# A change to a kernel

A Trainium2 kernel in raw Bass. Each change is traced through the code before it is run; then its result is given, and at the end why.

## The inputs

From the reference program:

~~~python
kernel_name = 'mk_macaron_d1_jaxref_r2_6da5e8'
~~~

The reference program's inputs, by name, type and shape:

~~~text
L0_attn_x: float32 [8, 1024, 512]
L0_attn_Wq: float32 [512, 512]
L0_attn_bq: float32 [512]
L0_attn_Wk: float32 [512, 512]
L0_attn_bk: float32 [512]
L0_attn_Wv: float32 [512, 512]
L0_attn_bv: float32 [512]
L0_attn_Wo: float32 [512, 512]
L0_attn_bo: float32 [512]
L0_ffn_w_router: float32 [512, 32]
L0_ffn_w_gate: float32 [32, 512, 512]
L0_ffn_w_up: float32 [32, 512, 512]
L0_ffn_w_down: float32 [32, 512, 512]
~~~

## The kernel

This version passes the check below. Parts that the changes do not touch are left out, as marked.

~~~python
import concourse.bass as bass
from concourse import mybir
from contextlib import ExitStack
F32 = mybir.dt.float32
F32R = mybir.dt.float32r
BF16 = mybir.dt.bfloat16
I32 = mybir.dt.int32
U32 = mybir.dt.uint32
ALU = mybir.AluOpType
ACT = mybir.ActivationFunctionType
AX = mybir.AxisListType
P = 128
B, L, D = 8, 1024, 512
T = B * L
NH, HD = 16, 32
# ... lines 16 to 18 left out
CW = 4 * (-(-C // (4 * CT)))
# ... lines 20 to 23 left out
TJ = 4
# ... lines 25 to 28 left out
def past(count):
    return max(count, 0) if isinstance(count, int) else count
# ... lines 31 to 47 left out
    def pair(i, more=True):
        body(i, 0, (i, 1), (i + 1, 0) if more else None)
        body(i, 1, (i + 1, 0) if more else None, (i + 1, 1) if more else None)
# ... lines 51 to 55 left out
    def pair(i, left=2):
        rs = [(i + k // 2, k % 2) if k // 2 <= left else None for k in range(6)]
        body(i, 0, rs[0:5])
        body(i, 1, rs[1:6])
# ... lines 60 to 64 left out
def rounds_by(depth, eng, n, body):
    assert n % depth == 0 and n >= 2 * depth
    for b in range(depth):
        body(0, b, depth)
    with eng.Fori(1, n // depth - 1) as i:
        for b in range(depth):
            body(i, b, depth)
    for b in range(depth):
        body(n // depth - 1, b, depth - 1 - b)
class Chain:
    def __init__(self, sem, steps):
        self.sem, self.steps = sem, steps
# ... lines 77 to 84 left out
class Space:
    def __init__(self, nc, name):
        self.nc, self.name, self.ctx, self.sems = nc, name, ExitStack(), []
    def sb(self, name, shape, dt=F32):
        return self.ctx.enter_context(self.nc.sbuf_tensor(f"{self.name}_{name}", shape, dt))
    def ps(self, name, shape, dt=F32):
        return self.ctx.enter_context(self.nc.psum_tensor(f"{self.name}_{name}", shape, dt))
    def bank(self, name, n):
        return self.ps(name, [P, BANK])[:, 0:n]
    def sem(self, name):
        self.sems.append(self.ctx.enter_context(self.nc.semaphore(f"{self.name}_{name}")))
        return self.sems[-1]
    def pair(self, make, name, *a):
        return [make(f"{name}_{i}", *a) for i in range(2)]
# ... lines 99 to 114 left out
def route(nc, name, moved, x_in, wr, cst, xn_out, table, y_zero, slot_out, gate_out, attn=None):
    S = Space(nc, name)
    sb, ps, sem = S.sb, S.ps, S.sem
    with S.ctx:
# ... lines 119 to 121 left out
        ones = sb("ones", [P, P], BF16)
# ... lines 123 to 149 left out
        seen = sb("seen", [P, E])
# ... lines 151 to 157 left out
        s_memset = sem("s_memset")
# ... lines 159 to 172 left out
        s_exp = sem("s_exp")
# ... lines 174 to 213 left out
        def _(sp):
# ... lines 215 to 250 left out
            def step(i, par, ahead):
                if attn and ahead[4]:
                    load_ao(*ahead[4])
                    load_inv(*ahead[4])
                if attn and ahead[1]:
                    store_xn(*ahead[1])
                if ahead[3]:
                    load(*ahead[3])
                if ahead[2]:
                    (store_x2 if attn else store_xn)(*ahead[2])
# ... lines 261 to 287 left out
        def _(pool):
# ... lines 289 to 311 left out
            def step(i, par, ahead):
                if attn and ahead[3]:
                    divide(*ahead[3])
                if after_first(i, par):
                    scatter(2 * i + par - 1, 1 - par)
                if attn and ahead[3]:
                    lo_ao(*ahead[3])
# ... lines 319 to 328 left out
        def _(act):
# ... lines 330 to 340 left out
            def exps(i, par):
                r = 2 * i + par
                act.wait_ge(s_shifted, r + 1)
                act.wait_ge(pick.sem, pick.steps * r)
                nc.scalar.activation(ex[:, :, :], shifted[:, :, :], ACT.Exp).then_inc(s_exp, 1)
# ... lines 346 to 357 left out
            def step(i, par, ahead):
                if after_first(i, par):
                    meta(2 * i + par - 1, 1 - par)
                exps(i, par)
                if ahead[1]:
                    copies(*ahead[1], (0, 1))
                if attn and ahead[3]:
                    hi_ao(*ahead[3])
                if ahead[2] and not attn:
                    norm(*ahead[2])
                if ahead[1]:
                    copies(*ahead[1], (2, 3))
                if ahead[2] and attn:
                    norm(*ahead[2])
# ... lines 372 to 384 left out
        def _(dve):
# ... lines 386 to 487 left out
            def step(i, par, ahead):
# ... lines 489 to 516 left out
        def _(pe):
# ... lines 518 to 522 left out
            def project(i, par, j):
# ... lines 524 to 527 left out
                for k in range(KD):
                    last = matmul3(nc, op[j][:, :], [a[:, k, j * P:(j + 1) * P] for a in ao[par]],
                                   [w[:, k, :] for w in wo], k == 0, k == KD - 1)
                last.then_inc(s_op, 1)
            def turn(i, par, j):
# ... lines 533 to 535 left out
                for k in range(KD):
                    last = nc.tensor.transpose(tp[j % 2][:, k, :], xn[par][:, j, k * P:(k + 1) * P], ident[:, :])
                last.then_inc(s_tp, 1)
            def products(i, par, j):
                r = 2 * i + par
                pe.wait_ge(s_xnT, TJ * r + j + 1)
                pe.wait_ge(s_shifted, r)
                pe.wait_ge(s_top, 2 * TJ * r)
                for k in range(KD):
                    last = nc.tensor.matmul(logits[:, j, :], xnT[j % 2][:, k, :], wr_sb[:, k, :],
                                            start=k == 0, stop=k == KD - 1)
                last.then_inc(s_logits, 1)
            def positions(i, par):
# ... lines 549 to 552 left out
                for j in range(TJ):
# ... lines 554 to 556 left out
                    last = nc.tensor.matmul(posp[:, j, :], ones[:, :], run[:, :], start=False, stop=True)
                last.then_inc(s_pos, 1)
            def step(i, par, ahead):
                for j in range(TJ + 1):
                    if attn and ahead[2] and j < TJ:
                        project(*ahead[2], j)
                    if ahead[1] and j < TJ:
                        turn(*ahead[1], j)
                    if j == (1 if attn else 0):
                        positions(i, par)
                    if ahead[1] and j > 0:
                        products(*ahead[1], j - 1)
# ... lines 569 to 578 left out
def experts(nc, name, moved, xn, table, wg, wu, wd, cst, y_out):
    S = Space(nc, name)
    sb, ps, sem = S.sb, S.ps, S.sem
    with S.ctx:
# ... lines 583 to 625 left out
        def _(sp):
# ... lines 627 to 636 left out
            def step(i, par, nxt, far):
                if far:
                    load_idx(*far)
                    load_raw(sp, *far)
                store(i, par)
# ... lines 642 to 649 left out
        def _(pool):
# ... lines 651 to 673 left out
        def _(act):
# ... lines 675 to 684 left out
            def step(i, par, nxt, far):
                e = 2 * i + par
                for f in range(KF):
                    n = KF * e + f
                    act.wait_ge(s_gu, n + 1)
                    act.wait_ge(s_af, past(n - 1))
                    nc.scalar.activation(sg[f % 2][:, :], gp[f % 2][:, :], ACT.Silu).then_inc(s_sg, 1)
                    if nxt and f < 2:
                        hi_weight(act, f, *nxt)
                if nxt:
                    hi_x(*nxt, 0)
                    hi_x(*nxt, 1)
                for c in range(CT):
                    store_y(i, par, c)
                    if nxt and c + 2 < KD:
                        hi_x(*nxt, c + 2)
                if nxt:
                    hi_weight(act, 2, *nxt)
# ... lines 703 to 708 left out
        def _(dve):
            def lo_x(i, par):
                e = 2 * i + par
                for k in range(KD):
                    dve.wait_ge(s_xh, KD * e + k + 1)
                    nc.vector.tensor_tensor(out=xT[1][:, k, :], in0=tp[k % 2][:, :],
                                            in1=xT[0][:, k, :].bitcast(F32), op=ALU.subtract).then_inc(s_xl, 1)
            def step(i, par, nxt, far):
                e = 2 * i + par
                for f in range(KF):
                    n = KF * e + f
                    dve.wait_ge(s_sg, n + 1)
                    dve.wait_ge(s_al, past(n - 1))
                    nc.vector.tensor_tensor(out=af[f % 2][:, :], in0=up[f % 2][:, :], in1=sg[f % 2][:, :],
                                            op=ALU.mult).then_inc(s_af, 1)
                    dve.wait_ge(s_af, n + 1)
                    dve.wait_ge(s_y, CT * e)
                    nc.vector.tensor_copy(aT[0][:, f, :], af[f % 2][:, :]).then_inc(s_ah, 1)
                    dve.wait_ge(s_ah, n + 1)
                    nc.vector.tensor_tensor(out=aT[1][:, f, :], in0=af[f % 2][:, :],
                                            in1=aT[0][:, f, :].bitcast(F32), op=ALU.subtract).then_inc(s_al, 1)
                    if nxt and f < 2:
                        lo_weight(dve, f, *nxt)
                if nxt:
                    lo_x(*nxt)
                    lo_weight(dve, 2, *nxt)
# ... lines 735 to 739 left out
        def _(pe):
            pe.wait_ge(s_const, 16)
            def turn(i, par, k):
                e = 2 * i + par
                pe.wait_ge(s_xg[par], 16 * CT * (i + 1))
                pe.wait_ge(s_xl, past(KD * e + k - 1))
                for c in range(CT):
                    last = nc.tensor.transpose(tp[k % 2][:, c * CW:(c + 1) * CW],
                                               xg[par][:, c, k * P:(k + 1) * P],
                                               ident[0:CW, 0:CW])
                last.then_inc(s_tp, 1)
            def gate_up(i, par):
                e = 2 * i + par
                pe.wait_ge(s_lo, 3 * e + 2)
                for f in range(KF):
                    n = KF * e + f
                    pe.wait_ge(s_af, past(n - 1))
                    for w, out in ((0, gp), (1, up)):
                        for k in range(KD):
                            if f == 0 and w == 0:
                                pe.wait_ge(s_xl, KD * e + k + 1)
                            last = matmul3(nc, out[f % 2][:, :],
                                           [s[:, k, f * P:(f + 1) * P] for s in split[w][par]],
                                           [s[:, k, :] for s in xT], k == 0, k == KD - 1)
                    last.then_inc(s_gu, 1)
            def down(i, par, c):
# ... lines 766 to 769 left out
                pe.wait_ge(s_yc, past(n - 1))
                for f in range(KF):
                    if c == 0:
                        pe.wait_ge(s_al, KF * e + f + 1)
                    last = matmul3(nc, yp[c % 2][:, :],
                                   [a[:, f, c * CW:(c + 1) * CW] for a in aT],
                                   [s[:, f, :] for s in split[2][par]], f == 0, f == KF - 1)
                last.then_inc(s_y, 1)
            def step(i, par, nxt, far):
                if nxt:
                    turn(*nxt, 0)
                    turn(*nxt, 1)
                for c in range(CT):
                    down(i, par, c)
                    if nxt and c + 2 < KD:
                        turn(*nxt, c + 2)
                if nxt:
                    gate_up(*nxt)
# ... lines 788 to 790 left out
            rounds_ahead(pe, E, step)
def qkv(nc, name, moved, x_in, xn_in, y, slot_in, gate_in, wT, bias, cst, x_out, q_out, k_out, v_out):
    S = Space(nc, name)
    sb, ps, sem = S.sb, S.ps, S.sem
    NB = 4
    with S.ctx:
        ident = sb("ident", [P, P])
        eps = sb("eps", [P, 1])
        cos = sb("cos", [P, L])
        sin = sb("sin", [P, L])
# ... lines 801 to 815 left out
        xT = [S.pair(sb, f"xT{par}", [P, KD, GROUP], F32R) for par in range(2)]
        qb = [sb(f"qb{t}", [P, GROUP]) for t in range(NB)]
        qs = [sb(f"qs{t}", [P, GROUP]) for t in range(NB)]
# ... lines 819 to 825 stand in the diff
        s_const = sem("s_const")
        s_wraw = [sem(f"s_wraw{m}") for m in range(3)]
        s_wh = sem("s_wh")
        s_w = sem("s_w")
        s_memset = sem("s_memset")
# ... lines 831 to 854 left out
        s_v = sem("s_v")
# ... lines 856 to 859 left out
        SWAP = [(d + HD // 2) % HD for d in range(HD)]
# ... lines 861 to 865 left out
        def _(sp):
            for dst, src in ((ident, cst["ident"]), (cos, cst["cos"]), (sin, cst["sin"])):
                sp.dma_start(dst[:, :], src).then_inc(s_const, 16)
# ... lines 869 to 871 left out
            def load(i, par):
# ... lines 873 to 875 left out
                sp.wait_ge(s_yg, past(16 * TJ * (r - 1)))
                sp.wait_ge(s_x1, past(TJ * (r - 1)))
# ... lines 878 to 880 left out
                sp.wait_ge(s_xa, past(TJ * (r - 1)))
# ... lines 882 to 888 left out
            def store_q(i, par, t):
# ... lines 890 to 892 left out
                for part, s in ((0, qh), (1, ql)):
                    sp.dma_start(out[part, bass.ds(i, 1), h0:h0 + P, par * GROUP:(par + 1) * GROUP].rearrange(
                        "o d q -> (o d) q"), s[t % NB][:, :].bitcast(F32)).then_inc(s_q_stored[t % NB], 16)
            def store_v(i, par, j):
                sp.wait_ge(s_v, TJ * (2 * i + par) + j + 1)
                sp.dma_start(v_out[bass.ds(i, 1), :, par * GROUP + j * P:par * GROUP + (j + 1) * P, :].rearrange(
# ... lines 899 to 908 left out
            def step(i, par, nxt, far):
                if far:
                    load(*far)
                for turn in range(NQ + TJ):
                    if far and turn == 0:
                        load_xn(*far)
                    if nxt and turn == 2:
                        store_x(*nxt)
                    if 2 <= turn < NQ + 2:
                        store_q(i, par, turn - 2)
                    if turn >= NQ:
                        store_v(i, par, turn - NQ)
            rounds_ahead(sp, NG, step)
# ... lines 922 to 924 left out
                sp.wait_ge(s_q_stored[t], 32 * NG * NQ // NB)
            for j in range(TJ):
                sp.wait_ge(s_v_stored[j], 16 * NG)
# ... lines 928 to 935 stand in the diff
                pool.wait_ge(*met)
                pool.wait_ge(s_meta[par], 32 * (i + 1))
                pool.wait_ge(s_x1, TJ * r)
                for j in range(TJ):
                    nc.gpsimd.indirect_dma_start(
                        out=yg[:, j, :], out_offset=None, in_=y,
                        in_offset=bass.IndirectOffsetOnAxis(ap=slot[par][:, j:j + 1], axis=0),
                        bounds_check=NOSLOT, oob_is_err=False).then_inc(s_yg, 16)
            def turn(i, par, t):
                n = NQ * (2 * i + par) + t
                pool.wait_ge(s_qb, n + 1)
                pool.wait_ge(s_ql, past(n - NB + 1))
# ... lines 948 to 952 left out
            def step(i, par, nxt, far):
                for t in range(NQ):
                    turn(i, par, t)
                if far:
                    gather(*far)
            pool.wait_ge(s_const, 96)
            gather(0, 0)
            gather(0, 1)
# ... lines 961 to 967 stand in the diff
                nc.scalar.activation(w[m][0][:, :, :], wraw[m][:, :, :], ACT.Copy).then_inc(s_wh, 1)
            def norm(i, par):
                r = 2 * i + par
                act.wait_ge(s_mv, TJ * (r + 1))
                nc.scalar.activation(std[:, :], mv[:, :, 1], ACT.Sqrt, bias=eps[:, 0:1]).then_inc(s_std, 1)
            def hi_x(i, par, j):
                n = TJ * (2 * i + par) + j
                act.wait_ge(s_tp, n + 1)
                act.wait_ge(s_vp, past(TJ * (2 * i + par - 1)))
                nc.scalar.activation(xT[par][0][:, :, j * P:(j + 1) * P], tp[j % 2][:, :, :],
                                     ACT.Copy).then_inc(s_xh, 1)
            def copy_q(i, par, t):
                n = NQ * (2 * i + par) + t
                act.wait_ge(s_pp, n + 1)
                act.wait_ge(s_qc, past(2 * (n - NB + 1)))
                nc.scalar.activation(qb[t % NB][:, :], pp[t % NB][:, :], ACT.Identity,
                                     bias=bqk[t // KD][:, t % KD:t % KD + 1]).then_inc(s_qb, 1)
            def hi_q(i, par, t):
# ... lines 986 to 988 left out
                nc.scalar.activation(qh[t % NB][:, :], qc[t % NB][:, :], ACT.Copy).then_inc(s_qh, 1)
            def step(i, par, nxt, far):
                for t in range(NQ):
                    if nxt and t >= 5:
                        hi_x(*nxt, t - 5)
                    copy_q(i, par, t)
                    if t >= 2:
                        hi_q(i, par, t - 2)
                    if nxt and t == 2:
                        norm(*nxt)
                if nxt:
                    hi_x(*nxt, 3)
                hi_q(i, par, NQ - 2)
                hi_q(i, par, NQ - 1)
            norm(0, 0)
            for j in range(TJ):
                hi_x(0, 0, j)
            rounds_ahead(act, NG, step)
# ... lines 1007 to 1013 stand in the diff
                                        op=ALU.subtract).then_inc(s_w, 1)
            def half(i, par):
                r = 2 * i + par
                dve.wait_ge(s_x[par], 16 * (i + 1))
                dve.wait_ge(s_xn_in, 16 * (r + 1))
                nc.vector.scalar_tensor_tensor(x[par][:, :, :].rearrange("p j n -> p (j n)"),
                                               xn[:, :, :].rearrange("p j n -> p (j n)"), 0.5,
                                               x[par][:, :, :].rearrange("p j n -> p (j n)"),
                                               ALU.mult, ALU.add).then_inc(s_half, 1)
            def add_y(i, par, js):
# ... lines 1024 to 1027 left out
                for j in js:
                    nc.vector.scalar_tensor_tensor(x[par][:, j, :], yg[:, j, :], gateh[par][:, j:j + 1],
                                                   x[par][:, j, :], ALU.mult, ALU.add).then_inc(s_x1, 1)
                for j in js:
                    dve.wait_ge(s_x1, TJ * r + j + 1)
                    dve.wait_ge(s_mv, past(TJ * r + j - 1))
# ... lines 1034 to 1041 left out
            def normalise(i, par):
# ... lines 1043 to 1048 left out
                for j in range(TJ):
                    nc.vector.tensor_scalar(xa[:, j, :], x[par][:, j, :], mv[:, j, 0:1], rstd[:, j:j + 1],
                                            ALU.subtract, ALU.mult).then_inc(s_xa, 1)
            def lo_x(i, par, j):
                n = TJ * (2 * i + par) + j
                dve.wait_ge(s_xh, n + 1)
                nc.vector.tensor_tensor(out=xT[par][1][:, :, j * P:(j + 1) * P], in0=tp[j % 2][:, :, :],
                                        in1=xT[par][0][:, :, j * P:(j + 1) * P].bitcast(F32),
                                        op=ALU.subtract).then_inc(s_xl, 1)
            def swap(i, par, t):
# ... lines 1059 to 1062 left out
                dve.wait_ge(s_rot, past(n - NB + 1))
                nc.vector.stream_shuffle(qs[t % NB][:, :], qb[t % NB][:, :], SWAP).then_inc(s_qs, 1)
            def rotate(i, par, t):
                n = NQ * (2 * i + par) + t
                dve.wait_ge(s_qc, 2 * (n + 1))
                nc.vector.tensor_tensor(out=qc[t % NB][:, :], in0=qc[t % NB][:, :], in1=qs[t % NB][:, :],
                                        op=ALU.add).then_inc(s_rot, 1)
            def lo_q(i, par, t):
                r = 2 * i + par
                dve.wait_ge(s_qh, NQ * r + t + 1)
                dve.wait_ge(s_q_stored[t % NB], 32 * (NQ // NB * r + t // NB))
                nc.vector.tensor_tensor(out=ql[t % NB][:, :], in0=qc[t % NB][:, :], in1=qh[t % NB][:, :].bitcast(F32),
                                        op=ALU.subtract).then_inc(s_ql, 1)
            def copy_v(i, par, j):
# ... lines 1077 to 1083 stand in the diff
                for t in range(NQ + TJ):
                    if nxt and t == 3:
                        normalise(*nxt)
# ... lines 1087 to 1110 left out
            rounds_ahead(dve, NG, step)
        @block.tensor
        def _(pe):
            pe.wait_ge(s_const, 96)
            pe.wait_ge(s_w, 3)
            def turn(i, par, j):
                n = TJ * (2 * i + par) + j
                pe.wait_ge(s_xa, n + 1)
                pe.wait_ge(s_xl, past(n - 1))
                for k in range(KD):
                    last = nc.tensor.transpose(tp[j % 2][:, k, :], xa[:, j, k * P:(k + 1) * P], ident[:, :])
                last.then_inc(s_tp, 1)
            def project(i, par, t):
                n = NQ * (2 * i + par) + t
                pe.wait_ge(s_qb, past(n - NB + 1))
                m, c = t // KD, t % KD
                for k in range(KD):
                    last = matmul3(nc, pp[t % NB][:, :], [s[:, k, c * P:(c + 1) * P] for s in w[m]],
                                   [s[:, k, :] for s in xT[par]], k == 0, k == KD - 1)
                last.then_inc(s_pp, 1)
            def values(i, par, j):
                n = TJ * (2 * i + par) + j
                pe.wait_ge(s_v, past(n - 1))
                for k in range(KD):
                    last = matmul3(nc, vp[j % 2][:, :], [s[:, k, j * P:(j + 1) * P] for s in xT[par]],
                                   [s[:, k, :] for s in w[2]], k == 0, k == KD - 1)
                last.then_inc(s_vp, 1)
            def step(i, par, nxt, far):
                r = 2 * i + par
                pe.wait_ge(s_xl, TJ * (r + 1))
                for t in range(NQ):
                    project(i, par, t)
                    if nxt and t >= 4:
                        turn(*nxt, t - 4)
                for j in range(TJ):
                    values(i, par, j)
            for j in range(TJ):
                turn(0, 0, j)
            rounds_ahead(pe, NG, step)
def attention(nc, name, q_in, k_in, v_in, cst, ao_out, sum_out):
    S = Space(nc, name)
    sb, ps, sem = S.sb, S.ps, S.sem
    NP = B * NH // 2
# ... lines 1154 to 1179 stand in the diff
        s_in = [sem(f"s_in{b}") for b in range(DEPTH)]
        s_mx = sem("s_mx")
        s_max = sem("s_max")
        s_big = sem("s_big")
# ... lines 1184 to 1199 stand in the diff
        def _(sp):
# ... lines 1201 to 1223 stand in the diff
                if not isinstance(i, int) or i + b > 0:
                    store(DEPTH * i + b - 1, (b + 1) % 2)
            load(0, 0)
            load(0, 1)
            rounds_by(DEPTH, sp, NP, step)
# ... lines 1229 to 1296 stand in the diff
            maxima(0, 0)
            rounds_by(DEPTH, dve, NP, step)
# ... lines 1299 to 1380 stand in the diff
    with S.ctx:
        x = S.pair(sb, "x", [P, TJ, D])
        xn = S.pair(sb, "xn", [P, TJ, D])
# ... lines 1384 to 1394 left out
        def rows(ap, i, par):
            return tiles(ap[bass.ds((2 * i + par) * GROUP, GROUP), :])
        def meta(ap, i, par):
            return ap[bass.ds(2 * i + par, 1), :, :].rearrange("o p j -> (o p) j")
        @block.sync
        def _(sp):
            def load(i, par):
                work_out(sp, TJ * (2 * i + par - 1))
                if not isinstance(i, int):
                    sp.wait_ge(*met)
                sp.wait_ge(s_x3, past(TJ * (2 * i + par - 1)))
# ... lines 1406 to 1412 left out
        def _(pool):
            def gather(i, par):
# ... lines 1415 to 1417 left out
                pool.wait_ge(s_x3, past(TJ * (2 * i + par - 1)))
                for j in range(TJ):
                    nc.gpsimd.indirect_dma_start(
                        out=yg[par][:, j, :], out_offset=None, in_=y,
                        in_offset=bass.IndirectOffsetOnAxis(ap=slot[par][:, j:j + 1], axis=0),
# ... lines 1423 to 1425 left out
        def _(dve):
            def add(i, par):
                r = 2 * i + par
                dve.wait_ge(s_x[par], 32 * (i + 1))
                flat = x[par][:, :, :].rearrange("p j n -> p (j n)")
                nc.vector.scalar_tensor_tensor(flat, xn[par][:, :, :].rearrange("p j n -> p (j n)"), 0.5, flat,
                                               ALU.mult, ALU.add).then_inc(s_half, 1)
                dve.wait_ge(s_half, r + 1)
                dve.wait_ge(s_yg[par], 16 * TJ * (i + 1))
                for j in range(TJ):
                    nc.vector.scalar_tensor_tensor(x[par][:, j, :], yg[par][:, j, :], gateh[par][:, j:j + 1],
                                                   x[par][:, j, :], ALU.mult, ALU.add).then_inc(s_x3, 1)
            rounds(dve, NG, add)
        @block.scalar
        def _(act):
# ... lines 1441 to 1446 left out
def macaron(nc, x, wq, bq, wk, bk, wv, bv, wo, bo, w_router, w_gate, w_up, w_down,
            c_ident, c_tri, c_iota, c_tok, c_cos, c_sin, out):
    cst = {"ident": c_ident, "tri": c_tri, "iota": c_iota, "tok": c_tok, "cos": c_cos, "sin": c_sin}
    def dram(name, shape, dt=F32):
        return nc.dram_tensor(name, shape, dt, kind="Internal").ap()
    xn = [dram(f"xn{n}", [T + 1, D]) for n in range(2)]
    table = [dram(f"table{n}", [NOSLOT, 1], I32) for n in range(2)]
    y = [dram(f"y{n}", [NOSLOT + 1, D]) for n in range(2)]
    slot = [dram(f"slot{n}", [NG, P, TJ], I32) for n in range(2)]
    gate = [dram(f"gate{n}", [NG, P, TJ]) for n in range(2)]
    x1 = dram("x1", [T, D])
# ... lines 1458 to 1464 stand in the diff
    def by_row(ap):
        return ap.rearrange("b d q -> (b d) q")
    moved = {n: [nc.alloc_semaphore(name=f"{n}_moved_{par}") for par in range(2)]
# ... lines 1468 to 1477 left out
def constants(np):
    inv = (np.float32(1.0) / np.float32(10000.0) ** (np.arange(0, HD, 2, dtype=np.float32) / np.float32(HD))).astype(np.float32)
    angle = np.arange(L, dtype=np.float32)[None, :] * np.tile(inv, 2 * P // HD)[:, None]
    sign = np.where(np.arange(P) % HD < HD // 2, np.float32(-1.0), np.float32(1.0))[:, None]
# ... lines 1482 to 1516 left out
~~~

## The check

Each version is built for the chip and then run in the instruction-level simulator with its race detector on. The run must end, and the outputs must be finite and agree with the reference within bounds. A version can fail by a data race, a semaphore race, a deadlock, NaN or inf, wrong values, a read of memory that it has not written, or a refusal by the build. The simulator fills memory that was never written with NaN and refuses most reads of bytes that still belong to an earlier tile.

## Change 1, to the kernel above

~~~diff
--- before.py
+++ after.py
@@ -819,7 +819,7 @@
         qc = [sb(f"qc{t}", [P, GROUP]) for t in range(NB)]
         qh = [sb(f"qh{t}", [P, GROUP], F32R) for t in range(NB)]
         ql = [sb(f"ql{t}", [P, GROUP], F32R) for t in range(NB)]
-        v = [sb(f"v{j}", [P, NH, 2 * HD]) for j in range(TJ)]
+        v = [sb(f"v{j}", [P, NH, HD]) for j in range(TJ)]
         tp = S.pair(ps, "tp", [P, KD, P])
         pp = [ps(f"pp{t}", [P, GROUP]) for t in range(NB)]
         vp = S.pair(ps, "vp", [P, D])
@@ -928,8 +928,6 @@
         @block.gpsimd
         def _(pool):
             nc.gpsimd.memset(eps[:, :], EPS).then_inc(s_memset, 1)
-            for b in range(TJ):
-                nc.gpsimd.memset(v[b][:, :, HD:2 * HD], 1.0).then_inc(s_memset, 1)
             def gather(i, par):
                 r = 2 * i + par
                 work_out(pool, 32 * (i + 1), TJ * r)
@@ -961,7 +959,7 @@
             rounds_ahead(pool, NG, step)
         @block.scalar
         def _(act):
-            act.wait_ge(s_memset, 1 + TJ)
+            act.wait_ge(s_memset, 1)
             act.wait_ge(s_const, 96)
             for m in range(3):
                 act.wait_ge(s_wraw[m], 16)
@@ -1007,7 +1005,7 @@
         @block.vector
         def _(dve):
             dve.wait_ge(s_const, 96)
-            dve.wait_ge(s_memset, 1 + TJ)
+            dve.wait_ge(s_memset, 1)
             for m in range(3):
                 dve.wait_ge(s_wh, m + 1)
                 nc.vector.tensor_tensor(out=w[m][1][:, :, :], in0=wraw[m][:, :, :], in1=w[m][0][:, :, :].bitcast(F32),
@@ -1077,7 +1075,7 @@
                 n = TJ * (2 * i + par) + j
                 dve.wait_ge(s_vp, n + 1)
                 dve.wait_ge(s_v_stored[j], 16 * (2 * i + par))
-                nc.vector.tensor_tensor(out=v[j][:, :, 0:HD],
+                nc.vector.tensor_tensor(out=v[j][:, :, :],
                                         in0=vp[j % 2][:, :].rearrange("p (h d) -> p h d", h=NH),
                                         in1=bv[:, :].rearrange("p (h d) -> p h d", h=NH), op=ALU.add).then_inc(s_v, 1)
             def step(i, par, nxt, far):
@@ -1154,26 +1152,33 @@
     KT = L // P
     HALF = L // 2
     SCALE = 1.0 / float(HD) ** 0.5
-    NM = 2 * KT * 2
-    MAXES = 5 * [(1, 1, 2, 1)] + [(1, 1, 0, 0), (0, 0, 0, 0), (0, 1, 2, 2)]
-    FIRST = sum(MAXES[-1])
-    assert sum(map(sum, MAXES)) == NM
+    NM = 2 * KT
+    CH = 4 * KT
+    NG2 = KT // 2
     DEPTH = 4
-    assert sum(map(sum, MAXES)) == NM
+    RING = 4
+    ROUGH = ((1, 1, 1), (1, 0, 1), (1, 1, 1), (1, 0, 1), (1, 1, 1), (0, 0, 0), (0, 0, 1), (1, 0, 1))
+    TURN = KT - 2
+    FIRST = sum(map(sum, ROUGH[TURN:]))
+    assert sum(map(sum, ROUGH)) == NM
     with S.ctx:
         ident = sb("ident", [P, P])
         identb = sb("identb", [P, P], BF16)
+        ones = sb("ones", [P, HD])
         qst = [sb(f"q{b}", [P, 2, L], F32R) for b in range(DEPTH)]
         kst = [sb(f"k{b}", [P, 2, L], F32R) for b in range(DEPTH)]
-        v = [sb(f"v{b}", [P, KT, 2, 2 * HD]) for b in range(DEPTH)]
-        pr = [S.pair(sb, f"p{h}", [P, L]) for h in range(2)]
-        halves = [sb(f"halves{h}", [P, KT, 2]) for h in range(2)]
-        big = [sb(f"big{h}", [P, KT]) for h in range(2)]
-        parts = [sb(f"parts{h}", [P, KT, HD], BF16) for h in range(2)]
-        o = S.pair(sb, "o", [P, L])
-        st = [ps(f"st{h}", [P, L]) for h in range(2)]
-        mx = ps("mx", [P, L])
-        op = ps("op", [P, L])
+        v = [sb(f"v{b}", [P, KT, 2, HD]) for b in range(DEPTH)]
+        pr = [[sb(f"p{h}_{t}", [P, L]) for t in range(RING)] for h in range(2)]
+        pairsum = [S.pair(sb, f"pairsum{h}", [P, L]) for h in range(2)]
+        halves = sb("halves", [P, KT, 2, 2])
+        big = sb("big", [P, 2, KT])
+        parts = sb("parts", [P, 2, KT, HD], BF16)
+        o = S.pair(sb, "o", [P, HALF])
+        z = S.pair(sb, "z", [P, HALF])
+        st = S.pair(ps, "st", [P, HALF])
+        mx = S.pair(ps, "mx", [P, 2, HALF])
+        op = ps("op", [P, HALF])
+        zp = ps("zp", [P, HALF])
         s_const = sem("s_const")
         s_memset = sem("s_memset")
         s_identb = sem("s_identb")
@@ -1184,16 +1189,20 @@
         s_mhi = sem("s_mhi")
         s_mlo = sem("s_mlo")
         s_row = sem("s_row")
-        s_rowq0 = sem("s_rowq0")
-        s_rowq1 = sem("s_rowq1")
-        s_st = [sem(f"s_st{h}") for h in range(2)]
-        s_exp = [sem(f"s_exp{h}") for h in range(2)]
-        s_pv = sem("s_pv")
+        s_rowq = [sem(f"s_rowq{h}") for h in range(2)]
+        s_st = sem("s_st")
+        s_exp = sem("s_exp")
+        s_add = sem("s_add")
+        s_v = sem("s_v")
+        s_z = sem("s_z")
         s_o = sem("s_o")
+        s_zo = sem("s_zo")
         s_o_stored = S.pair(sem, "s_o_stored")
+        s_z_stored = S.pair(sem, "s_z_stored")
         block = S.block()
         N_OUT = 4
-        N_IN = 6 + 1
+        N_IN = 3 + 5 + 1
+        KBLK = ((0, 1, 0), (1, 0, 0))
         def ahead(i, b, k):
             return i + (b + k) // DEPTH, (b + k) % DEPTH
         @block.sync
@@ -1201,23 +1210,31 @@
             sp.dma_start(ident[:, :], cst["ident"]).then_inc(s_const, 16)
             def load(i, b):
                 p = DEPTH * i + b
+                sp.wait_ge(s_st, past(CH * (p - DEPTH + 1)))
+                src = (bass.ds(p * (2 * HD), 2 * HD), slice(None))
+                for blk, part in enumerate((0, 0, 1)):
+                    sp.dma_start(qst[b][blk * HD:(blk + 1) * HD, :, :].bitcast(F32),
+                                 q_in[part, src[0], :].rearrange("(h d) q -> d h q", h=2)).then_inc(s_in[b], 16)
+                sp.dma_start(kst[b][2 * HD:3 * HD, :, :].bitcast(F32),
+                             k_in[0, src[0], :].rearrange("(h d) q -> d h q", h=2)).then_inc(s_in[b], 16)
                 for h in range(2):
-                    sp.wait_ge(s_st[h], past(KT * (p - DEPTH + 1)))
-                for blk, (qp, kp) in enumerate(((0, 0), (0, 1), (1, 0))):
-                    for dst, src, part in ((qst, q_in, qp), (kst, k_in, kp)):
-                        sp.dma_start(dst[b][blk * HD:(blk + 1) * HD, :, :].bitcast(F32),
-                                     src[part, bass.ds(p * (2 * HD), 2 * HD), :].rearrange(
-                                         "(h d) q -> d h q", h=2)).then_inc(s_in[b], 16)
-                sp.wait_ge(s_pv, past(KT * (p - DEPTH + 1)))
+                    for blk in range(2):
+                        sp.dma_start(kst[b][blk * HD:(blk + 1) * HD, h, :].bitcast(F32),
+                                     k_in[KBLK[h][blk], bass.ds(p * (2 * HD) + h * HD, HD), :]).then_inc(s_in[b], 16)
+                sp.wait_ge(s_v, past(KT * (p - DEPTH + 1)))
                 sp.dma_start(v[b][:, :, :, :].rearrange("p t h c -> p t (h c)"), v_in[bass.ds(p, 1), :, :].rearrange(
                     "o (t p) c -> p (o t) c", p=P)).then_inc(s_in[b], 16)
             def store(p, par):
                 sp.wait_ge(s_o, p + 1)
                 for h in range(2):
-                    sp.dma_start(ao_out[bass.ds(p * (2 * HD) + h * HD, HD), :],
-                                 o[par][2 * h * HD:(2 * h + 1) * HD, :]).then_inc(s_o_stored[par], 16)
-                    sp.dma_start(sum_out[bass.ds(2 * p + h, 1), :],
-                                 o[par][(2 * h + 1) * HD:(2 * h + 1) * HD + 1, :]).then_inc(s_o_stored[par], 16)
+                    for c in range(2):
+                        sp.dma_start(ao_out[bass.ds(p * (2 * HD) + h * HD, HD), c * HALF:(c + 1) * HALF],
+                                     o[par][(2 * h + c) * HD:(2 * h + c + 1) * HD, :]).then_inc(s_o_stored[par], 16)
+                sp.wait_ge(s_zo, p + 1)
+                for h in range(2):
+                    for c in range(2):
+                        sp.dma_start(sum_out[bass.ds(2 * p + h, 1), c * HALF:(c + 1) * HALF],
+                                     z[par][(2 * h + c) * HD:(2 * h + c) * HD + 1, :]).then_inc(s_z_stored[par], 16)
             def step(i, b, left):
                 if left >= 2:
                     load(*ahead(i, b, 2))
@@ -1229,68 +1246,89 @@
             store(NP - 1, 1)
             for par in range(2):
                 sp.wait_ge(s_o_stored[par], 16 * N_OUT * (NP // 2))
+                sp.wait_ge(s_z_stored[par], 16 * N_OUT * (NP // 2))
         @block.gpsimd
         def _(pool):
-            for h in range(2):
-                nc.gpsimd.memset(parts[h][:, :, :], 0.0).then_inc(s_memset, 1)
+            nc.gpsimd.memset(parts[:, :, :, :], 0.0).then_inc(s_memset, 1)
+            nc.gpsimd.memset(ones[:, :], 1.0).then_inc(s_memset, 1)
             pool.wait_ge(s_memset, 2)
-            for h in range(2):
-                for b in range(DEPTH):
-                    nc.gpsimd.memset(kst[b][3 * HD:4 * HD, h, :].bitcast(F32), -1.0).then_inc(s_memset, 1)
+            for b in range(DEPTH):
+                nc.gpsimd.memset(kst[b][3 * HD:4 * HD, :, :].bitcast(F32), -1.0).then_inc(s_memset, 1)
+            def add(p, g, h):
+                pool.wait_ge(s_exp, CH * p + 4 * (2 * g + 1) + 2 * h + 2)
+                pool.wait_ge(s_z, past(NG2 * p + g - 1))
+                nc.gpsimd.tensor_tensor(out=pairsum[h][g % 2][:, :], in0=pr[h][2 * g % RING][:, :],
+                                        in1=pr[h][(2 * g + 1) % RING][:, :], op=ALU.add).then_inc(s_add, 1)
+            def step(i, b, left):
+                for g in range(NG2):
+                    for h in range(2):
+                        add(DEPTH * i + b, g, h)
+            rounds_by(DEPTH, pool, NP, step)
         @block.scalar
         def _(act):
-            def exps(p, kt, h):
-                n = KT * p + kt
-                act.wait_ge(s_st[h], n + 1)
-                act.wait_ge(s_pv, past(n - 1))
-                nc.scalar.activation(pr[h][kt % 2][:, :], st[h][:, :], ACT.Exp, scale=SCALE).then_inc(s_exp[h], 1)
+            def exps(p, kt, x):
+                h, c = x // 2, x % 2
+                if c == 0:
+                    act.wait_ge(s_v, past(KT * p + kt - RING + 1))
+                    act.wait_ge(s_add, past(2 * (NG2 * p + (kt - RING) // 2) + h + 1))
+                act.wait_ge(s_st, CH * p + 4 * kt + x + 1)
+                nc.scalar.activation(pr[h][kt % RING][:, c * HALF:(c + 1) * HALF], st[c][:, :], ACT.Exp,
+                                     scale=SCALE).then_inc(s_exp, 1)
             def copy_row(i, b):
                 act.wait_ge(s_row, DEPTH * i + b + 1)
-                nc.scalar.activation(qst[b][3 * HD:4 * HD, 1, :], mx[2 * HD:3 * HD, :],
-                                     ACT.Copy).then_inc(s_rowq1, 1)
+                nc.scalar.activation(qst[b][3 * HD:4 * HD, 1, :],
+                                     mx[1][2 * HD:3 * HD, :, :].rearrange("p c q -> p (c q)"),
+                                     ACT.Copy).then_inc(s_rowq[1], 1)
+            def copy_o(p, par, k):
+                act.wait_ge(s_v, KT * (p + 1))
+                act.wait_ge(s_o_stored[par], 16 * N_OUT * k)
+                nc.scalar.activation(o[par][:, :], op[:, :], ACT.Copy).then_inc(s_o, 1)
+            def copy_z(p, par, k):
+                act.wait_ge(s_z, NG2 * (p + 1))
+                act.wait_ge(s_z_stored[par], 16 * N_OUT * k)
+                nc.scalar.activation(z[par][:, :], zp[:, :], ACT.Copy).then_inc(s_zo, 1)
             def step(i, b, left):
                 p = DEPTH * i + b
-                par = b % 2
-                for kt in range(1, KT):
-                    exps(p, kt, 0)
-                    if left and kt == KT - 1:
-                        copy_row(*ahead(i, b, 1))
-                    exps(p, kt, 1)
-                if left:
-                    for h in range(2):
-                        exps(p + 1, 0, h)
-                act.wait_ge(s_pv, KT * (p + 1))
-                act.wait_ge(s_o_stored[par], 16 * N_OUT * (DEPTH // 2 * i + b // 2))
-                nc.scalar.activation(o[par][:, :], op[:, :], ACT.Copy).then_inc(s_o, 1)
+                last = None
+                if not isinstance(i, int) or i + b > 0:
+                    k = DEPTH // 2 * i + b // 2 if b % 2 else DEPTH // 2 * i + b // 2 - 1
+                    last = p - 1, (b + 1) % 2, k
+                for kt in range(KT):
+                    for x in range(4):
+                        exps(p, kt, x)
+                        if last and (kt, x) == (0, 2):
+                            copy_o(*last)
+                        if last and (kt, x) == (3, 0):
+                            copy_z(*last)
+                        if left and (kt, x) == (TURN, 3):
+                            copy_row(*ahead(i, b, 1))
             copy_row(0, 0)
-            for h in range(2):
-                exps(0, 0, h)
             rounds_by(DEPTH, act, NP, step)
+            copy_o(NP - 1, 1, NP // 2 - 1)
+            copy_z(NP - 1, 1, NP // 2 - 1)
         @block.vector
         def _(dve):
             dve.wait_ge(s_const, 16)
-            dve.wait_ge(s_memset, 2 + 2 * DEPTH)
+            dve.wait_ge(s_memset, 2 + DEPTH)
             nc.vector.tensor_copy(identb[:, :], ident[:, :]).then_inc(s_identb, 1)
             def maxima(i, b):
                 p = DEPTH * i + b
                 for n in range(NM):
-                    h, qt, c = n // (2 * KT), n // 2 % KT, n % 2
                     dve.wait_ge(s_mx, NM * p + n + 1)
-                    nc.vector.tensor_reduce(out=halves[h][:, qt, c:c + 1], in_=mx[:, c * HALF:(c + 1) * HALF],
+                    nc.vector.tensor_reduce(out=halves[:, n // 2, n % 2, :], in_=mx[n % 2][:, :, :],
                                             axis=AX.X, op=ALU.max).then_inc(s_max, 1)
                 dve.wait_ge(s_max, NM * (p + 1))
-                for h in range(2):
-                    nc.vector.tensor_tensor(out=big[h][:, :], in0=halves[h][:, :, 0], in1=halves[h][:, :, 1],
-                                            op=ALU.max).then_inc(s_big, 1)
-                dve.wait_ge(s_big, 2 * p + 2)
-                for h in range(2):
-                    nc.vector.tensor_copy(parts[h][:, :, 0], big[h][:, :]).then_inc(s_mhi, 1)
-                dve.wait_ge(s_mhi, 2 * p + 2)
-                for h in range(2):
-                    nc.vector.tensor_tensor(out=parts[h][:, :, 1], in0=big[h][:, :], in1=parts[h][:, :, 0],
-                                            op=ALU.subtract).then_inc(s_mlo, 1)
+                nc.vector.tensor_tensor(out=big[:, :, :], in0=halves[:, :, 0, :].rearrange("p t h -> p h t"),
+                                        in1=halves[:, :, 1, :].rearrange("p t h -> p h t"),
+                                        op=ALU.max).then_inc(s_big, 1)
+                dve.wait_ge(s_big, p + 1)
+                nc.vector.tensor_copy(parts[:, :, :, 0], big[:, :, :]).then_inc(s_mhi, 1)
+                dve.wait_ge(s_mhi, p + 1)
+                nc.vector.tensor_tensor(out=parts[:, :, :, 1], in0=big[:, :, :], in1=parts[:, :, :, 0],
+                                        op=ALU.subtract).then_inc(s_mlo, 1)
                 dve.wait_ge(s_row, p + 1)
-                nc.vector.tensor_copy(qst[b][3 * HD:4 * HD, 0, :], mx[3 * HD:4 * HD, :]).then_inc(s_rowq0, 1)
+                nc.vector.tensor_copy(qst[b][3 * HD:4 * HD, 0, :],
+                                      mx[1][3 * HD:4 * HD, :, :].rearrange("p c q -> p (c q)")).then_inc(s_rowq[0], 1)
             def step(i, b, left):
                 if left:
                     maxima(*ahead(i, b, 1))
@@ -1299,82 +1337,102 @@
         @block.tensor
         def _(pe):
             pe.wait_ge(s_const, 16)
-            pe.wait_ge(s_memset, 2 + 2 * DEPTH)
+            pe.wait_ge(s_memset, 2 + DEPTH)
             pe.wait_ge(s_identb, 1)
             def rough(i, b, n):
                 p = DEPTH * i + b
-                h, qt, c = n // (2 * KT), n // 2 % KT, n % 2
+                qt, c = n // 2, n % 2
                 if n == 0:
                     pe.wait_ge(s_in[b], 16 * N_IN * (i + 1))
-                    pe.wait_ge(s_rowq0, p)
-                    pe.wait_ge(s_rowq1, p)
+                if n == 1:
+                    for h in range(2):
+                        pe.wait_ge(s_rowq[h], p)
                 pe.wait_ge(s_max, past(NM * p + n - 1))
-                nc.tensor.matmul(mx[:, c * HALF:(c + 1) * HALF], qst[b][0:3 * HD, h, qt * P:(qt + 1) * P],
-                                 kst[b][0:3 * HD, h, c * HALF:(c + 1) * HALF],
-                                 start=True, stop=True).then_inc(s_mx, 1)
+                for h in range(2):
+                    last = nc.tensor.matmul(mx[n % 2][:, h, :], qst[b][h * HD:(h + 1) * HD, h, qt * P:(qt + 1) * P],
+                                            kst[b][h * HD:(h + 1) * HD, h, c * HALF:(c + 1) * HALF],
+                                            start=True, stop=True)
+                last.then_inc(s_mx, 1)
             def row(i, b):
                 p = DEPTH * i + b
                 pe.wait_ge(s_max, NM * (p + 1))
-                pe.wait_ge(s_mlo, 2 * (p + 1))
+                pe.wait_ge(s_mlo, p + 1)
+                for qt in range(KT):
+                    for h in range(2):
+                        last = nc.tensor.matmul(
+                            mx[1][(3 - h) * HD:(4 - h) * HD, qt // (KT // 2), qt % (KT // 2) * P:(qt % (KT // 2) + 1) * P],
+                            parts[:, h, qt, :], identb[:, :], start=True, stop=True)
+                last.then_inc(s_row, 1)
+            def scores(p, b, kt, x):
+                h, c = x // 2, x % 2
+                if kt == 0 and c == 0:
+                    pe.wait_ge(s_rowq[h], p + 1)
+                pe.wait_ge(s_exp, past(CH * p + 4 * kt + x - 1))
+                nc.tensor.matmul(st[c][:, :], kst[b][:, h, kt * P:(kt + 1) * P],
+                                 qst[b][:, h, c * HALF:(c + 1) * HALF], start=True, stop=True).then_inc(s_st, 1)
+            def products(p, b, kt):
+                pe.wait_ge(s_exp, CH * p + 4 * kt + 4)
+                if kt == 0:
+                    pe.wait_ge(s_o, p)
                 for h in range(2):
-                    out = mx[(3 - h) * HD:(4 - h) * HD, :]
-                    for qt in range(KT):
-                        last = nc.tensor.matmul(out[:, qt * P:(qt + 1) * P], parts[h][:, qt, :], identb[:, :],
-                                                start=True, stop=True)
-                last.then_inc(s_row, 1)
-            def scores(p, b, kt, h):
-                n = KT * p + kt
-                if kt == 0:
-                    pe.wait_ge((s_rowq0, s_rowq1)[h], p + 1)
-                pe.wait_ge(s_exp[h], n)
-                for c in range(2):
-                    last = nc.tensor.matmul(st[h][:, c * HALF:(c + 1) * HALF],
-                                            kst[b][:, h, kt * P:(kt + 1) * P],
-                                            qst[b][:, h, c * HALF:(c + 1) * HALF], start=True, stop=True)
-                last.then_inc(s_st[h], 1)
-            def products(p, b, kt, c):
-                if c == 0:
-                    for h in range(2):
-                        pe.wait_ge(s_exp[h], KT * p + kt + 1)
-                    if kt == 0:
-                        pe.wait_ge(s_o, p)
+                    for c in range(2):
+                        last = nc.tensor.matmul(op[(2 * h + c) * HD:(2 * h + c + 1) * HD, :], v[b][:, kt, h, :],
+                                                pr[h][kt % RING][:, c * HALF:(c + 1) * HALF],
+                                                start=kt == 0, stop=kt == KT - 1)
+                last.then_inc(s_v, 1)
+            def totals(p, g):
+                pe.wait_ge(s_add, 2 * (NG2 * p + g) + 2)
+                if g == 0:
+                    pe.wait_ge(s_zo, p)
                 for h in range(2):
-                    last = nc.tensor.matmul(op[2 * h * HD:2 * (h + 1) * HD, c * HALF:(c + 1) * HALF],
-                                            v[b][:, kt, h, :], pr[h][kt % 2][:, c * HALF:(c + 1) * HALF],
-                                            start=kt == 0, stop=kt == KT - 1)
-                if c == 1:
-                    last.then_inc(s_pv, 1)
-            for n in range(NM):
-                rough(0, 0, n)
-            row(0, 0)
+                    for c in range(2):
+                        last = nc.tensor.matmul(zp[(2 * h + c) * HD:(2 * h + c + 1) * HD, :], ones[:, :],
+                                                pairsum[h][g % 2][:, c * HALF:(c + 1) * HALF],
+                                                start=g == 0, stop=g == NG2 - 1)
+                last.then_inc(s_z, 1)
             def step(i, b, left):
                 p = DEPTH * i + b
                 nxt = ahead(i, b, 1)
+                before = not isinstance(i, int) or i + b > 0
                 n = FIRST
                 for kt in range(KT):
-                    if kt == KT - 1:
+                    if kt > 0:
+                        products(p, b, kt - 1)
+                    elif before:
+                        products(p - 1, (b - 1) % DEPTH, KT - 1)
+                    if kt in (0, 2) and before:
+                        totals(p - 1, 2 + kt // 2)
+                    if kt in (4, 6):
+                        totals(p, kt // 2 - 2)
+                    if kt == TURN:
                         n = 0
                     for part in range(4):
-                        if part >= 2:
-                            products(p, b, kt, part - 2)
+                        if part < 2:
+                            scores(p, b, kt, 2 + part)
                         elif kt + 1 < KT:
-                            scores(p, b, kt + 1, part)
+                            scores(p, b, kt + 1, part - 2)
                         elif left:
-                            scores(p + 1, nxt[1], 0, part)
-                        if left and kt == KT - 2 and part == 1:
+                            scores(p + 1, nxt[1], 0, part - 2)
+                        if kt == TURN and part == 0 and left:
                             row(*nxt)
-                        for _ in range(MAXES[kt][part]):
-                            if kt == KT - 1:
+                        if part < 3 and ROUGH[kt][part]:
+                            if kt >= TURN:
                                 if left >= 2:
                                     rough(*ahead(i, b, 2), n)
                             elif left:
                                 rough(*nxt, n)
                             n += 1
-            for h in range(2):
-                scores(0, 0, 0, h)
+            for n in range(NM):
+                rough(0, 0, n)
+            row(0, 0)
             for n in range(FIRST):
                 rough(0, 1, n)
+            for x in range(2):
+                scores(0, 0, 0, x)
             rounds_by(DEPTH, pe, NP, step)
+            products(NP - 1, DEPTH - 1, KT - 1)
+            for g in (2, 3):
+                totals(NP - 1, g)
 def combine(nc, name, moved, x_in, xn_in, y, slot_in, gate_in, x_out):
     S = Space(nc, name)
     sb, sem = S.sb, S.sem
@@ -1458,7 +1516,7 @@
     x2 = dram("x2", [T, D])
     q = dram("q", [2, B, D, L])
     k = dram("k", [2, B, D, L])
-    v = dram("v", [B, NH // 2, L, 4 * HD])
+    v = dram("v", [B, NH // 2, L, 2 * HD])
     ao = dram("ao", [B, D, L])
     sums = dram("sums", [B * NH, L])
     inverse = dram("inverse", [B, KD, P // HD, 1, L])
~~~

### Trace

**1. The diff, hunk by hunk** (KT=8, HALF=512, NP=64, HD=32, CH=32, NM=16, NG2=4, TURN=6).
- qkv: `v` shrinks to [P,NH,HD], the ones memsets go, `s_memset` waits drop to 1, `copy_v` writes all of `v[j]`.
- Constants and buffers: ROUGH, RING=4, `ones`, `pairsum`, `z`; PSUM `st` pair, `mx` pair [P,2,HALF], `op`, `zp`.
- Semaphores: `s_rowq`, single `s_st` and `s_exp`, `s_add`, `s_v`, `s_z`, `s_zo`, `s_z_stored`; N_IN=9; KBLK.
- SP: K loads per head, stores per quadrant, final waits.
- Pool: memsets and a new `add`.
- ACT: `exps` per half, `copy_o`, `copy_z`.
- DVE: maxima cover both heads in one instruction.
- PE: `rough` issues two K=32 matmuls; new `totals`; schedule rewritten.
- DRAM `v` becomes [.., L, 2*HD].

**2. qkv.** One memset (`eps`) remains and both waits are 1. An SBUF row of 16×32 matches 8 head pairs × 64 in DRAM. Part of `store_v` is left out (lines 899 to 908).

**3. Space and counts.** PSUM: `st` 2 banks, `mx` 2×2, `op` 1, `zp` 1, 8 of 8. SBUF per partition: q 32, k 32, v 8, pr 32, pairsum 16, o and z 8 KiB plus small tiles, about 130 KiB, far below the limit. ROUGH row sums 3+2+3+2+3+0+1+2=16=NM; FIRST=1+2=3. Load DMAs: 3+1+4+1=9=N_IN. Memsets: 2+DEPTH=6, as waited. `parts` is zeroed before DVE passes that wait, and `ones` is set before PE passes it.

**4. Values of the stacked product.** Q blocks are (0,0,1). For head 0, K blocks are (0,1,0); for head 1, (1,0,0). Both sum hi·hi, hi·lo and lo·hi. `rough` for h=0 uses block 0 (q0,k0); for h=1 block 1 (q0, `KBLK[1][1]`=0). Both are hi·hi, an approximate maximum that cancels between numerator and sum. Block 3 is −1 in K and the maximum row in Q.

**5. Do the two `rough` matmuls collide in PSUM?** They read partitions 0–31 and 32–63, so they are different row tiles. The Trainium skill, "PSUM — Partial Sum Buffer", warns that different row tiles writing one bank at once collide. The outputs are `mx[n%2][:, h, :]`, 512 fp32 each, one bank per h, so the pair is apart. Consecutive `rough` n, n+1 use different tiles; n+2 waits `s_max >= NM*p+n+1`, which follows `s_mx` of n. `row` writes `mx[1]` only after `s_max >= NM*(p+1)`, and `rough` n=1 rewrites it after `s_rowq[h] >= p`. n=0 touches `mx[0]` only, last read by reduce 14 of the pair before, covered by `s_max >= NM*p-1`. The two row copies read quadrants 3 (DVE) and 2 (ACT) of `mx[1]`; the same page measures different quadrants of a bank as clean.

**6. The `st` ring.** Index m=32p+4kt+x writes `st[x%2]`. PE order is (0,0),(0,1), then per kt x=2,3 and the next kt's 0,1, so the order is sequential. The wait `s_exp >= m-1` means exp m−2, the last reader of that bank, is done. ACT waits `s_st >= m+1`. The ring is closed both ways.

**7. The `pr` ring.** `exps` at kt overwrites the slot of kt−4. `s_v >= 8p+kt-3` covers `products` kt−4. For adds, with p=0, kt=4, h=0: 2·0+0+1=1, add(g=0,h=0), which reads slots 0,1. kt=6, h=1: 2·1+2=4, add(1,1). p=1, kt=0: (−4)//2=−2, 2·(4−2)+1=5, add(p=0,g=2,h=0), which reads kt 4,5. Correct. `add` waits 32p+4(2g+1)+2h+2, both halves of kt=2g+1. `products` waits 32p+4kt+4.

**8. `pairsum`, `op`, `zp`.** `add` with G=4p+g waits `s_z >= G-1`, so `totals` G−2 has finished reading slot g%2. `totals` waits `s_add >= 2G+2`. Order on PE: totals(p,0), (p,1) at kt 4, 6, then (p,2), (p,3) at kt 0, 2 of p+1, so `s_z` counts G in order. The four accumulation groups of `op` and `zp` lie on partitions 0, 32, 64, 96, one quadrant each, and `start` clears only its own quadrant. Restarts wait `s_o >= p` and `s_zo >= p`. `copy_o` waits `s_v >= 8(p+1)`, `copy_z` `s_z >= 4(p+1)`.

**9. Deadlock?** At kt=0 of pair p, PE runs products(p−1,7), needing `s_exp >= 32p`; scores (p−1,7,2..3) were issued at kt=7. `copy_o(p-1)` sits after exp (0,2), whose score follows that `products`. products(p,0) at kt=1 needs exp (0,3), which follows `copy_o`. `copy_z(p-1)` after exp (3,0) needs totals(p−1,3) at PE kt=2, before score (3,0). Exp at kt=4 needs add(p,0), which waits `s_z >= 4p-1`, met at kt=0. add(p,2) needs totals(p,0) at kt=4, which needs only add(p,0). At kt=6, `row(p+1)` follows rough n=3..15 (13 slots in kt 0–4); `copy_row` after exp (6,3) needs only `row`; rough(p+2, n=1) at kt=7 part 0 waits on it, and score (6,3) was issued earlier. Prologue: rough(0,1,1) waits `s_rowq >= 1`, from `copy_row(0,0)` and `maxima(0,0)`, neither needing a score. On SP, load(p+2) waits `s_st >= 32(p-1)` and `s_v >= 8(p-1)`, met at the start of pair p−1; store(p−1) ends near kt=3 of p, load(p+3) follows and is needed at kt=6 of p+1. No cycle shows.

**10. Reloading q/k/v.** load(p) waits for all scores of p−4. Those follow `rough` and the row copies of that slot. The Trainium skill, "TensorE: Matmul & The Clock Gate", states matmuls end in program order, so `s_st` covers the earlier `rough`. Block 3 of `qst[b]` is rewritten after `s_row >= p+1`, from matmuls later than scores of p−4. `s_in[b]` is waited only at full multiples of 144.

**11. Store counts.** For last=p−1, k = earlier uses of that parity: i=0,b=1 gives 0 (pair 0); b=2 gives 1−1=0 (pair 1); b=3 gives 1 (pair 2); i=1,b=0 gives 1 (pair 3). The final copy uses 31, and SP ends at 64·32. Store p+2 of a parity needs `s_o >= p+3`, which follows the wait on store p, so totals cannot be met early.

**12. Same-engine neighbours.** DVE: `big` follows `s_max`, `parts` follows `s_big`, `s_mhi`. `halves` of the next pair is written after `s_mx`, downstream of `s_rowq`. `parts` is rewritten after `dve.wait_ge(s_row, p+1)`. Pool operands are all SBUF, and `add` outputs are ordered through `s_z`. In the loop, `past` passes register counts unclamped; i≥1 keeps them positive.

**13. Output layout.** `o[(2h+c)*32..]` goes to head h, columns c·512; `z` row (2h+c)·32 holds the same column sums. All 128 partitions of `op` and `zp` are written before copying. Output at partition 96 is a listed tile position, and fp32 `ones` matches fp32 `pairsum`.

**14. Weighing.** No fault emerged from waits, banks, counts or values. The riskiest new access is the row-tiled pair in `rough`, closed by `mx[n % 2][:, h, :]` with `pe.wait_ge(s_max, past(NM * p + n - 1))`; next is n=0 no longer waiting on `s_rowq`, safe because `row` uses only `mx[1]`. Residual risk lies in register pressure from the added semaphores and in unseen lines. The forecast is a pass.

Verdict before the run: it passes the check (chance of passing: 77 in 100).

### Result

The version passed the check. It also gave the right result on a Trainium2 chip.

## Why change 1 passed

A near version failed with a data race:

~~~text
RaceCondition: Serialization hazard (Pool instruction with Q7 core 6 writing SBUF partitions 96-111 then Pool instruction with Q7 core 0 writing SBUF partitions 96-111): the earlier instruction is Pool instruction #493 and engine Pool is only synchronized with Pool instructions through #491 when the current instruction issues; two Q7 cores both reading, or both writing, the same 16 SBUF partitions at the same time can corrupt data and hang the Pool engine (seen on trn2 hardware). Make the Pool engine wait for the earlier instruction's completion before it issues the current one.
Earlier instruction:
[cut]
~~~

From that version to this one:

~~~diff
--- before.py
+++ after.py
@@ -1252,4 +1252,5 @@
             nc.gpsimd.memset(parts[:, :, :, :], 0.0).then_inc(s_memset, 1)
             nc.gpsimd.memset(ones[:, :], 1.0).then_inc(s_memset, 1)
+            pool.wait_ge(s_memset, 2)
             for b in range(DEPTH):
                 nc.gpsimd.memset(kst[b][3 * HD:4 * HD, :, :].bitcast(F32), -1.0).then_inc(s_memset, 1)
~~~

The weakest place was the rewritten block of Pool memsets in `attention`. The memsets of `parts[:, :, :, :]` and `ones[:, :]` start at partition 0 and cover all 128 partitions. Q7 cores are counted from the operand's start partition, so core 6 writes partitions 96-111 there. The memsets of `kst[b][3 * HD:4 * HD, :, :]` start at partition 96, where core 0 writes 96-111.

The deciding rule comes from the message: two Q7 cores writing the same 16 SBUF partitions at once can corrupt data and hang the Pool engine, and the message names partitions, not bytes. The Trainium skill, "GPSIMD Engine Reference", adds that consecutive Pool instructions are no barrier between the cores.

`pool.wait_ge(s_memset, 2)` closes the hazard: each full-width memset adds 1, so the first `kst` memset issues only after both have completed. The near version lacks that line and failed with core 6 followed by core 0 on partitions 96-111. The earlier instruction, #493, is likely `ones` or `parts`, and the later one is likely the first `kst` memset. The same wait stood in the earlier passing kernel after its two `parts[h]` memsets, and this change kept it with a count that still matches.

The trace in hindsight. The pass was forecast without the line that mattered: no step weighs `pool.wait_ge(s_memset, 2)` or the full-width memsets followed by memsets starting at partition 96. Step 3 counted "2+DEPTH=6" for DVE and PE alone; step 12 checked the Pool operands' memory and the `add` outputs. Steps 5 to 11 carried the forecast, and their counts recompute. Step 3's "about 130 KiB" stands: 32+32+8+32+16+8=128, and `parts` with the small tiles adds about 2 KiB. Two statements are false, without harm to the verdict. Step 9 says totals(p,0) "needs only add(p,0)", but `totals` at `g == 0` also waits `s_zo >= p`; `copy_z` of pair p−1, after exp (3,0), meets that wait. Step 12 puts the next pair's writes of `halves` downstream of `s_rowq`, but `rough` waits on `s_rowq` only at `n == 1`; the write for n=0 is safe because that `rough` follows `row` on PE, which waits `pe.wait_ge(s_mlo, p + 1)`. Step 2 rested on left-out `store_v` lines. The build and the chip run settle the doubts on register pressure and unseen lines for this run.

To carry over. When a change adds or reorders Pool compute instructions, compare the start partitions of neighbours on that queue. Where they differ and both write, or both read, overlapping partitions, as with a 128-partition memset followed by one starting at 96, confirm that a wait or an explicit drain between them covers the earlier completion, a wait with the right count.
